# A change to a kernel

A Trainium2 kernel in Tile. Each change is traced through the code before it is run; then its result is given, and at the end why.

## The inputs

From the reference program:

~~~python
kernel_name = 'mk_seq_preln_d1_jaxref_r2_9c740d'
~~~

The reference program's inputs, by name, type and shape:

~~~text
L0_attn_x: float32 [8, 1024, 512]
L0_attn_W_DQ: float32 [512, 128]
L0_attn_W_UQ: float32 [128, 512]
L0_attn_W_QR: float32 [128, 256]
L0_attn_W_DKV: float32 [512, 128]
L0_attn_W_UK: float32 [128, 512]
L0_attn_W_UV: float32 [128, 512]
L0_attn_W_KR: float32 [512, 16]
L0_attn_W_O: float32 [512, 512]
L0_ffn_w_gate: float32 [1408, 512]
L0_ffn_w_up: float32 [1408, 512]
L0_ffn_w_down: float32 [512, 1408]
~~~

## The kernel

This version passes the check below.

~~~python
from collections import deque
from contextlib import ExitStack
import numpy as np
import concourse.bass as bass
import concourse.tile as tile
from concourse import mybir
from concourse.masks import make_identity
from concourse._compat import with_exitstack
F32 = mybir.dt.float32
U32 = mybir.dt.uint32
AF = mybir.ActivationFunctionType
ALU = mybir.AluOpType
AX = mybir.AxisListType
PSUM = bass.MemoryType.PSUM
P = 128
B, S, D = 8, 1024, 512
NH, DH, DR = 16, 32, 16
LAT = 128
FF = 1408
EPS = 1e-5
NQ = NH // 4
U = 512
NT = U // P
NDC = D // P
NFC = FF // P
BLK = 16
FCH = [(0, 512), (512, 512), (1024, 384)]
SM_SCALE = 1.0 / float(np.sqrt(np.float32(DH + DR)))
E_HI = float(np.exp(80.0 * SM_SCALE))
E_LO = float(np.exp(-80.0 * SM_SCALE))
EXP_MASK = 0x7F800000
MAGIC = 1.5 * 2.0**22
BELOW_ONE = 1.0 - 2.0**-24
@with_exitstack
def tile_mla_then_fp4_ffn(
    ctx: ExitStack,
    tc: tile.TileContext,
    x: bass.AP,
    w_dq: bass.AP,
    w_q: bass.AP,
    w_dkv: bass.AP,
    w_uk: bass.AP,
    w_uv: bass.AP,
    w_kr: bass.AP,
    w_o: bass.AP,
    w_gate: bass.AP,
    w_up: bass.AP,
    w_down: bass.AP,
    rope: bass.AP,
    fold: bass.AP,
    out: bass.AP,
):
    nc = tc.nc
    const = ctx.enter_context(tc.tile_pool(name="const", bufs=1))
    p1 = ctx.enter_context(tc.tile_pool(name="p1", bufs=1))
    p2 = ctx.enter_context(tc.tile_pool(name="p2", bufs=2))
    p3 = ctx.enter_context(tc.tile_pool(name="p3", bufs=3))
    p4 = ctx.enter_context(tc.tile_pool(name="p4", bufs=4))
    small = ctx.enter_context(tc.tile_pool(name="small", bufs=2))
    ps_sc = ctx.enter_context(tc.tile_pool(name="ps_sc", bufs=2, space=PSUM))
    ps_av = ctx.enter_context(tc.tile_pool(name="ps_av", bufs=1, space=PSUM))
    ps_t = ctx.enter_context(tc.tile_pool(name="ps_t", bufs=2, space=PSUM))
    ident = const.tile([P, P], F32, name="ident")
    make_identity(nc, ident)
    ones = const.tile([P, DH], F32, name="ones")
    nc.vector.memset(ones, 1.0)
    neg_half = const.tile([P, 1], F32, name="neg_half")
    nc.vector.memset(neg_half, -0.5)
    wdq = const.tile([P, NDC, LAT], F32, name="wdq")
    wdkv = const.tile([P, NDC, LAT], F32, name="wdkv")
    wkr = const.tile([P, NDC, 32], F32, name="wkr")
    wqc = const.tile([P, NH, DH], F32, name="wqc")
    wqr = const.tile([P, NH, DH], F32, name="wqr")
    wuk = const.tile([P, NH, DH], F32, name="wuk")
    wuv = const.tile([P, NH * DH], F32, name="wuv")
    wo = const.tile([P, NDC, D], F32, name="wo")
    rope_sb = const.tile([P, S], F32, name="rope_sb")
    fold_sb = const.tile([P, 4, 32], F32, name="fold_sb")
    wg_T = const.tile([P, NDC, FF], F32, name="wg_T")
    wu_T = const.tile([P, NDC, FF], F32, name="wu_T")
    wd_T = const.tile([P, NFC, D], F32, name="wd_T")
    def rows_of(u, t):
        b, hf = divmod(u, 2)
        r0 = hf * U + t * P
        return b, slice(r0, r0 + P)
    def load_x(u, t, pool, tag):
        b, rows = rows_of(u, t)
        xt = pool.tile([P, D], F32, tag=tag, name=f"{tag}_{u}_{t}")
        nc.sync.dma_start(out=xt, in_=x[b, rows, :])
        return xt
    ahead = {t: load_x(0, t, p2, "xl") for t in range(2)}
    nc.scalar.dma_start(out=wdkv, in_=w_dkv.rearrange("(c p) n -> p c n", p=P))
    nc.scalar.dma_start(out=wdq, in_=w_dq.rearrange("(c p) n -> p c n", p=P))
    nc.scalar.dma_start(out=wkr, in_=w_kr.rearrange("(c p) n -> p c n", p=P)[:, :, 32:64])
    for g in range(4):
        nc.scalar.dma_start(out=rope_sb[32 * g : 32 * g + 32, :], in_=rope[32:64, :])
        for k in range(4):
            nc.scalar.dma_start(out=fold_sb[32 * g : 32 * g + 32, k, :], in_=fold[32:64, 32:64])
    by_head = lambda w: w.rearrange("p (h n) -> p h n", n=64)
    nc.scalar.dma_start(out=wqc, in_=by_head(w_q)[:, :, 0:32])
    nc.scalar.dma_start(out=wqr, in_=by_head(w_q)[:, :, 32:64])
    nc.scalar.dma_start(out=wuk, in_=by_head(w_uk)[:, :, 0:32])
    nc.scalar.dma_start(out=wuv, in_=w_uv)
    nc.scalar.dma_start(out=wo, in_=w_o.rearrange("(c p) n -> p c n", p=P))
    def bank(name):
        return ps_t.tile([P, 512], F32, tag="t", name=name)
    def turn(src, dst, n):
        pt = bank("pt").rearrange("p (n k) -> p n k", k=P)
        for i in range(n):
            nc.tensor.transpose(pt[:, i, :], src[:, i * P : (i + 1) * P], ident)
        nc.scalar.copy(dst, pt[:, 0:n, :])
    def quantize(q, width):
        nb = width // BLK
        q3 = q.rearrange("p (b k) -> p b k", k=BLK)
        am = p1.tile([P, 88], F32, tag="am", name="am")[:, :nb]
        sc = p1.tile([P, 88], F32, tag="sc", name="sc")[:, :nb]
        rs = p1.tile([P, 88], F32, tag="rs", name="rs")[:, :nb]
        nc.vector.tensor_reduce(am, q3, AX.X, ALU.max, apply_absolute_value=True)
        nc.vector.tensor_scalar(sc, am, 1.0 / 6.0, None, ALU.mult)
        nc.vector.scalar_tensor_tensor(rs, sc, -4.0, am, ALU.mult, ALU.add)
        nc.vector.scalar_tensor_tensor(rs, sc, -2.0, rs, ALU.mult, ALU.add)
        nc.vector.scalar_tensor_tensor(sc, rs, 1.0 / 6.0, sc, ALU.mult, ALU.add)
        nc.vector.tensor_scalar(sc, sc, 1e-12, None, ALU.max)
        nc.vector.reciprocal(rs, sc)
        nc.vector.tensor_scalar(rs, rs, BELOW_ONE, None, ALU.mult)
        step = width if width <= 512 else width // 2
        for o in range(0, width, step):
            part, bl = q[:, o : o + step], slice(o // BLK, (o + step) // BLK)
            nbl = step // BLK
            part3 = part.rearrange("p (b k) -> p b k", k=BLK)
            m = p1.tile([P, FF // 2], F32, tag="m", name="m")[:, :step]
            nc.vector.tensor_tensor(
                part3, part3, rs[:, bl].unsqueeze(2).to_broadcast([P, nbl, BLK]), ALU.mult
            )
            nc.vector.tensor_scalar(
                m.bitcast(U32), part.bitcast(U32), EXP_MASK, None, ALU.bitwise_and
            )
            nc.vector.tensor_scalar(m, m, 1.0, MAGIC, ALU.max, ALU.mult)
            nc.vector.tensor_tensor(part, part, m, ALU.add)
            nc.vector.tensor_tensor(part, part, m, ALU.subtract)
            nc.vector.tensor_tensor(
                part3, part3, sc[:, bl].unsqueeze(2).to_broadcast([P, nbl, BLK]), ALU.mult
            )
    def weight_pieces():
        chunks = []
        for c in range(NFC):
            rows = slice(c * P, (c + 1) * P)
            chunks.append((w_gate[rows, :], wg_T[:, :, rows], D))
            chunks.append((w_up[rows, :], wu_T[:, :, rows], D))
        for c in range(NDC):
            rows = slice(c * P, (c + 1) * P)
            for off, width in FCH:
                f0 = off // P
                chunks.append(
                    (w_down[rows, off : off + width], wd_T[:, f0 : f0 + width // P, rows], width)
                )
        before = []
        def piece(chunk):
            if chunk is not None:
                src, dst, width = chunk
                raw = p2.tile([P, FF], F32, tag="h", name="wraw")[:, :width]
                nc.sync.dma_start(out=raw, in_=src)
                quantize(raw, width)
            if before:
                turn(*before.pop())
            if chunk is not None:
                before.append((raw, dst, width // P))
        return [(0.5, lambda c=c: piece(c)) for c in [*chunks, None]]
    def normed(src, dst):
        st = small.tile([P, 6], F32, tag="st", name="st")
        mv = small.tile([P, 2], F32, tag="mv", name="mv")
        ve = small.tile([P, 1], F32, tag="ve", name="ve")
        rstd = small.tile([P, 1], F32, tag="rstd", name="rstd")
        nc.vector.bn_stats(st, src)
        nc.vector.bn_aggr(mv, st)
        nc.vector.tensor_scalar(ve, mv[:, 1:2], EPS, None, ALU.add)
        nc.gpsimd.tensor_tensor(rstd, ve, neg_half, ALU.pow)
        nc.vector.tensor_scalar(dst, src, mv[:, 0:1], rstd, ALU.subtract, ALU.mult)
    proj = {}
    def project_pieces(u):
        hf = u % 2
        state = {}
        def norm(t):
            if t in ahead:
                xt = ahead.pop(t)
            else:
                xt = load_x(u, t, p2, "xl")
            normed(xt, xt)
            state[t] = xt
        def rows_turned(t):
            g, k = divmod(t, 2)
            if k == 0:
                state["xnT"] = p1.tile([P, NDC, 256], F32, tag="xnT", name=f"xnT_{u}_{g}")
            turn(state.pop(t), state["xnT"][:, :, k * P : (k + 1) * P], NDC)
        def latent(g):
            if g == 0:
                proj[u] = tuple(
                    pool.tile([P, U], F32, tag=tag, name=f"{tag}_{u}")
                    for pool, tag in ((p2, "cq"), (p2, "ckv"), (p3, "kr"))
                )
            cq, ckv, kr = proj[u]
            xnT = state["xnT"]
            cols = slice(g * 256, (g + 1) * 256)
            pr = bank("pr")
            for i in range(NDC):
                nc.tensor.matmul(
                    pr[32 * i : 32 * i + 32, :256],
                    lhsT=wkr[:, i, :],
                    rhs=xnT[:, i, :],
                    start=True,
                    stop=True,
                )
            krp = p1.tile([P, 256], F32, tag="krp", name="krp")
            tab = rope_sb[:, hf * U + g * 256 : hf * U + (g + 1) * 256]
            nc.vector.tensor_tensor(krp, pr[:, :256], tab, ALU.mult)
            for w, dst in ((wdkv, ckv), (wdq, cq)):
                pp = bank("pp")
                for i in range(NDC):
                    nc.tensor.matmul(
                        pp[:, :256],
                        lhsT=w[:, i, :],
                        rhs=xnT[:, i, :],
                        start=(i == 0),
                        stop=(i == NDC - 1),
                    )
                nc.scalar.copy(dst[:, cols], pp[:, :256])
            pf = bank("pf")
            nc.tensor.matmul(
                pf[:, :256], lhsT=fold_sb.rearrange("p a b -> p (a b)"), rhs=krp, start=True, stop=True
            )
            nc.scalar.copy(kr[:, cols], pf[:, :256])
        def piece(k):
            if k == 0:
                norm(0)
                norm(1)
            elif k in (1, 2):
                rows_turned(k - 1)
            elif k == 3:
                latent(0)
                norm(2)
                norm(3)
            elif k in (4, 5):
                rows_turned(k - 2)
            else:
                latent(1)
        cost = (0.0, 0.5, 0.5, 4.5, 0.5, 0.5, 4.5)
        return [(cost[k], lambda k=k: piece(k)) for k in range(7)]
    values = {}
    def project_v(u):
        _, ckv, _ = proj[u]
        v = p2.tile([P, NT, NH * DH], F32, tag="v", name=f"v_{u}")
        for t in range(NT):
            pv = bank("pv")
            nc.tensor.matmul(
                pv, lhsT=ckv[:, t * P : (t + 1) * P], rhs=wuv, start=True, stop=True
            )
            nc.scalar.copy(v[:, t, :], pv)
        values[u] = v
    keys = {}
    def project_quad(u, hq):
        b, hf = divmod(u, 2)
        cq, ckv, _ = proj[u]
        heads = slice(4 * hq, 4 * hq + 4)
        quad = lambda w: w[:, heads, :].rearrange("p h n -> p (h n)")
        pk = bank("pk")
        nc.tensor.matmul(pk, lhsT=quad(wuk), rhs=ckv, start=True, stop=True)
        if hf == 0:
            kT = p4.tile([P, U], F32, tag="kT0", name=f"kT0_{u}_{hq}")
        else:
            kT = p2.tile([P, U], F32, tag="kT1", name=f"kT1_{u}_{hq}")
        nc.scalar.copy(kT, pk)
        keys[u, hq] = kT
        pq = bank("pq")
        nc.tensor.matmul(pq, lhsT=quad(wqc), rhs=cq, start=True, stop=True)
        qc = p2.tile([P, U], F32, tag="qc", name=f"qc_{u}_{hq}")
        nc.scalar.copy(qc, pq)
        pr = bank("pqr")
        nc.tensor.matmul(pr, lhsT=quad(wqr), rhs=cq, start=True, stop=True)
        qr = p2.tile([P, U], F32, tag="qr", name=f"qr_{u}_{hq}")
        nc.vector.tensor_tensor(qr, pr, rope_sb[:, hf * U : (hf + 1) * U], ALU.mult)
        return qc, qr
    pending = deque()
    def flush(n):
        while len(pending) > n:
            pending.popleft()()
    def score_step(u, hq, j, qc, qr, acc, aT):
        b, hf = divmod(u, 2)
        first_q = max(0, j - 4 * hf)
        off = first_q * P
        uk = 2 * b + j // 4
        blk = slice((j % 4) * P, (j % 4 + 1) * P)
        pairs = [ps_sc.tile([P, 2, 512], F32, tag="sc", name="sc_ps") for _ in range(2)]
        for keys_T, q_T, begin in ((keys[uk, hq], qc, True), (proj[uk][2], qr, False)):
            for i in range(4):
                rows = slice(32 * i, 32 * i + 32)
                nc.tensor.matmul(
                    pairs[i // 2][:, i % 2, off:],
                    lhsT=keys_T[rows, blk],
                    rhs=q_T[rows, off:],
                    start=begin,
                    stop=not begin,
                    tile_position=(32 * i, 0),
                )
        weights = []
        for sc in pairs:
            pT = p4.tile([P, 2, 512], F32, tag="pT", name="pT")
            nc.scalar.activation(pT[:, :, off:], sc[:, :, off:], AF.Exp, scale=SM_SCALE)
            nc.vector.tensor_scalar(
                pT[:, :, off:], pT[:, :, off:], E_HI, E_LO, ALU.min, ALU.max
            )
            if j >= 4 * hf:
                diag = pT[:, :, off : off + P]
                nc.gpsimd.affine_select(
                    out=diag,
                    in_=diag,
                    pattern=[[0, 2], [1, P]],
                    compare_op=ALU.is_ge,
                    fill=0.0,
                    base=0,
                    channel_multiplier=-1,
                )
            weights.append(pT)
        last = j == 4 * hf + 3
        def weigh():
            v = values[uk]
            if j == 0:
                acc.extend(
                    ps_av.tile([P, U], F32, tag=tag, name=tag) for tag in ("num", "den")
                )
            num, den = acc
            for dst, own in ((num, True), (den, False)):
                for i in range(4):
                    h = 4 * hq + i
                    nc.tensor.matmul(
                        dst[32 * i : 32 * i + 32, off:],
                        lhsT=v[:, j % 4, h * DH : (h + 1) * DH] if own else ones,
                        rhs=weights[i // 2][:, i % 2, off:],
                        start=(j == 0),
                        stop=last,
                        skip_group_check=True,
                    )
            if last:
                rc = p1.tile([P, FF // 2], F32, tag="m", name="rc")[:, :U]
                nc.vector.reciprocal(rc, den)
                nc.vector.tensor_tensor(aT, num, rc, ALU.mult)
        pending.append(weigh)
    fillers = deque()
    quads = {}
    def attention(u):
        hf = u % 2
        nj = 4 * hf + 4
        widths = [U - max(0, j - 4 * hf) * P for j in range(nj)]
        whole, spent = NQ * sum(widths), 0
        total, gone = sum(c for c, _ in fillers), 0.0
        aTs = []
        for hq in range(NQ):
            qc, qr = quads.pop((u, hq))
            acc = []
            aT = p4.tile([P, U], F32, tag="aT", name=f"aT_{u}_{hq}")
            aTs.append(aT)
            for j in range(nj):
                score_step(u, hq, j, qc, qr, acc, aT)
                flush(1)
                if hq == 0 and j == 0:
                    project_v(u)
                if j == nj // 2 - 1 and hq + 1 < NQ:
                    quads[u, hq + 1] = project_quad(u, hq + 1)
                spent += widths[j]
                while fillers and gone * whole < total * spent:
                    c, run = fillers.popleft()
                    run()
                    gone += c
        return aTs
    def attention_out(u, t, aTs, xr):
        po = bank("po")
        for i in range(NQ):
            nc.tensor.matmul(
                po,
                lhsT=aTs[i][:, t * P : (t + 1) * P],
                rhs=wo[:, i, :],
                start=(i == 0),
                stop=(i == NQ - 1),
            )
        nc.vector.tensor_tensor(xr, po, xr, ALU.add)
    def ffn_pieces(u, aTs):
        xs, ys, hs = {}, {}, {}
        def out_proj(t):
            xs[t] = load_x(u, t, p4, "xr")
            attention_out(u, t, aTs, xs[t])
        def begin(t):
            y = p1.tile([P, D], F32, tag="y", name="y")
            normed(xs[t], y)
            quantize(y, D)
            ys[t] = y
        def hidden(t, w, off, width):
            pg = bank("pg")[:, :width]
            for i in range(NDC):
                nc.tensor.matmul(
                    pg,
                    lhsT=ys[t][:, i, :],
                    rhs=w[:, i, off : off + width],
                    start=(i == 0),
                    stop=(i == NDC - 1),
                )
            return pg
        def gate(t, k):
            if k == 0:
                yT = p1.tile([P, NDC, P], F32, tag="yT", name="yT")
                turn(ys[t], yT, NDC)
                ys[t] = yT
                hs[t] = p2.tile([P, FF], F32, tag="h", name="h")
            off, width = FCH[k]
            nc.scalar.copy(hs[t][:, off : off + width], hidden(t, wg_T, off, width))
            if k == 2:
                nc.scalar.activation(hs[t], hs[t], AF.Silu)
        def up(t, k):
            off, width = FCH[k]
            h = hs[t][:, off : off + width]
            nc.vector.tensor_tensor(h, hidden(t, wu_T, off, width), h, ALU.mult)
            if k == 2:
                quantize(hs[t], FF)
        def down(t):
            h = hs.pop(t)
            hT = p1.tile([P, NFC, P], F32, tag="hT", name="hT")
            for off, width in FCH:
                f0, n = off // P, width // P
                turn(h[:, off : off + width], hT[:, f0 : f0 + n, :], n)
            pd = bank("pd")
            for i in range(NFC):
                nc.tensor.matmul(
                    pd, lhsT=hT[:, i, :], rhs=wd_T[:, i, :], start=(i == 0), stop=(i == NFC - 1)
                )
            xt = xs.pop(t)
            nc.vector.tensor_tensor(xt, pd, xt, ALU.add)
            b, rows = rows_of(u, t)
            nc.sync.dma_start(out=out[b, rows, :], in_=xt)
        outs = [(1.8, lambda t=t: out_proj(t)) for t in range(NT)]
        outs.append((0.0, lambda: begin(0)))
        body = []
        for t in range(NT):
            for k in range(3):
                body.append((1.7 + (0.5 if k == 0 else 0.0), lambda t=t, k=k: gate(t, k)))
            if t + 1 < NT:
                body.append((0.0, lambda t=t: begin(t + 1)))
            for k in range(3):
                body.append((1.7, lambda t=t, k=k: up(t, k)))
            if t > 0:
                body.append((6.2, lambda t=t: down(t - 1)))
        return outs, body, [(6.2, lambda: down(NT - 1))]
    n_units = 2 * B
    def first_quad(u):
        quads[u, 0] = project_quad(u, 0)
    for _, run in project_pieces(0):
        run()
    first_quad(0)
    for u in range(n_units):
        more = u + 1 < n_units
        ahead_pieces = project_pieces(u + 1) if more else []
        next_quad = [(2.6, lambda u=u: first_quad(u + 1))] if more else []
        if u == 0:
            fillers.extend([*ahead_pieces, *next_quad, *weight_pieces()])
        else:
            outs, body, tail = ffn_pieces(u - 1, aTs)
            fillers.extend([*ahead_pieces[:4], *outs, *ahead_pieces[4:6], *body])
            fillers.extend([*ahead_pieces[6:], *next_quad, *tail])
        aTs = attention(u)
        while fillers:
            fillers.popleft()[1]()
    flush(0)
    outs, body, tail = ffn_pieces(n_units - 1, aTs)
    for _, run in [*outs, *body, *tail]:
        run()
def _rope_table():
    f = np.float32
    inv = f(10000.0) ** (-np.arange(0, DR, 2, dtype=f) / f(DR))
    ang = np.arange(S, dtype=f)[:, None] * inv.astype(f)
    cos, sin = np.cos(ang).T, np.sin(ang).T
    table = np.ones((2, 64, S), f)
    table[:, 32:48] = np.repeat(cos, 2, axis=0)
    table[:, 48:64:2] = -sin
    table[:, 49:64:2] = sin
    return np.ascontiguousarray(table.reshape(P, S))
def _fold():
    m = np.zeros((P, P), np.float32)
    for h in (32, 96):
        for i in range(DR):
            for r in (0, DR):
                for c in (0, DR):
                    m[h + r + i, h + c + i] = 1.0
    return m
def _swapped(w):
    r, n = w.shape
    return w.reshape(r, n // 2, 2)[:, :, ::-1].reshape(r, n)
def kernel(**inputs):
    import concourse.bacc as _bacc
    from concourse.bass_utils import run_bass_kernel_spmd as _run
    a = {k: np.asarray(v) for k, v in inputs.items()}
    w_qr, w_kr = a["L0_attn_W_QR"], a["L0_attn_W_KR"]
    heads = lambda w, d: w.reshape(LAT, NH, d)
    w_q = np.concatenate(
        [heads(a["L0_attn_W_UQ"], DH), heads(w_qr, DR), heads(_swapped(w_qr), DR)], axis=2
    ).reshape(LAT, NH * 64)
    uk = heads(a["L0_attn_W_UK"], DH)
    w_uk = np.concatenate([uk, np.zeros_like(uk)], axis=2).reshape(LAT, NH * 64)
    one = np.concatenate([np.zeros((D, 32), w_kr.dtype), w_kr, _swapped(w_kr)], axis=1)
    w_kr2 = np.concatenate([one, one], axis=1)
    given = [
        ("x", a["L0_attn_x"]),
        ("w_dq", a["L0_attn_W_DQ"]),
        ("w_q", w_q),
        ("w_dkv", a["L0_attn_W_DKV"]),
        ("w_uk", w_uk),
        ("w_uv", a["L0_attn_W_UV"]),
        ("w_kr", w_kr2),
        ("w_o", a["L0_attn_W_O"]),
        ("w_gate", a["L0_ffn_w_gate"]),
        ("w_up", a["L0_ffn_w_up"]),
        ("w_down", a["L0_ffn_w_down"]),
        ("rope", _rope_table()),
        ("fold", _fold()),
    ]
    nc = _bacc.Bacc("TRN2", target_bir_lowering=False, num_devices=1)
    arrays, args = {}, []
    for name, v in given:
        v = np.ascontiguousarray(v)
        arrays[f"in_{name}_dram"] = v
        args.append(
            nc.dram_tensor(
                f"in_{name}_dram", v.shape, mybir.dt.from_np(v.dtype), kind="ExternalInput"
            ).ap()
        )
    args.append(nc.dram_tensor("out_0_dram", (B, S, D), F32, kind="ExternalOutput").ap())
    with tile.TileContext(nc) as tc:
        tile_mla_then_fp4_ffn(tc, *args)
    r = _run(nc, [arrays], core_ids=[0])
    return r.results[0]["out_0_dram"]
~~~

## The check

Each version is built for the chip and then run in the instruction-level simulator with its race detector on. The run must end, and the outputs must be finite and agree with the reference within bounds. A version can fail by a data race, a semaphore race, a deadlock, NaN or inf, wrong values, a read of memory that it has not written, or a refusal by the build. The simulator fills memory that was never written with NaN and refuses most reads of bytes that still belong to an earlier tile. Tile gives a tile its slot at its first write; tiles of one tag take their slots in the order in which the code first writes them, while other ready work may be reordered; a deadlock over slots is found when the kernel is built. The race detector takes semaphore waits and drains, with what follows from them, as order. Queue order serves between TensorE's matmuls and transposes, except in the row-tile case below; on another engine it does not order a compute instruction's write after an earlier compute instruction's read, whatever the distance. It also counts as data races, when nothing orders them, two engines on one PSUM bank and 32-partition quadrant, reads included; two matmuls from different row tiles of one tiling mode into one bank and quadrant; and two Pool instructions in which different Q7 cores both read or both write the same 16 partitions, the cores being counted from each operand's start partition. A wait on an engine's compute instruction covers its earlier compute instructions. Most reads of SBUF or PSUM bytes last written under another tensor's name are refused, padding included.

## Change 1, to the kernel above

~~~diff
--- before.py
+++ after.py
@@ -57,9 +57,12 @@
     p3 = ctx.enter_context(tc.tile_pool(name="p3", bufs=3))
     p4 = ctx.enter_context(tc.tile_pool(name="p4", bufs=4))
     small = ctx.enter_context(tc.tile_pool(name="small", bufs=2))
-    ps_sc = ctx.enter_context(tc.tile_pool(name="ps_sc", bufs=2, space=PSUM))
+    ps_sc = ctx.enter_context(tc.tile_pool(name="ps_sc", bufs=1, space=PSUM))
     ps_av = ctx.enter_context(tc.tile_pool(name="ps_av", bufs=1, space=PSUM))
     ps_t = ctx.enter_context(tc.tile_pool(name="ps_t", bufs=2, space=PSUM))
+    dram = ctx.enter_context(
+        tc.tile_pool(name="dram", bufs=2 * B * NT, space=bass.MemoryType.DRAM)
+    )
     ident = const.tile([P, P], F32, name="ident")
     make_identity(nc, ident)
     ones = const.tile([P, DH], F32, name="ones")
@@ -88,7 +91,7 @@
         xt = pool.tile([P, D], F32, tag=tag, name=f"{tag}_{u}_{t}")
         nc.sync.dma_start(out=xt, in_=x[b, rows, :])
         return xt
-    ahead = {t: load_x(0, t, p2, "xl") for t in range(2)}
+    ahead = {t: load_x(0, t, p3, "xl") for t in range(2)}
     nc.scalar.dma_start(out=wdkv, in_=w_dkv.rearrange("(c p) n -> p c n", p=P))
     nc.scalar.dma_start(out=wdq, in_=w_dq.rearrange("(c p) n -> p c n", p=P))
     nc.scalar.dma_start(out=wkr, in_=w_kr.rearrange("(c p) n -> p c n", p=P)[:, :, 32:64])
@@ -184,7 +187,7 @@
             if t in ahead:
                 xt = ahead.pop(t)
             else:
-                xt = load_x(u, t, p2, "xl")
+                xt = load_x(u, t, p3, "xl")
             normed(xt, xt)
             state[t] = xt
         def rows_turned(t):
@@ -289,12 +292,12 @@
         off = first_q * P
         uk = 2 * b + j // 4
         blk = slice((j % 4) * P, (j % 4 + 1) * P)
-        pairs = [ps_sc.tile([P, 2, 512], F32, tag="sc", name="sc_ps") for _ in range(2)]
+        sc = ps_sc.tile([P, 4, 512], F32, tag="sc", name="sc_ps")
         for keys_T, q_T, begin in ((keys[uk, hq], qc, True), (proj[uk][2], qr, False)):
             for i in range(4):
                 rows = slice(32 * i, 32 * i + 32)
                 nc.tensor.matmul(
-                    pairs[i // 2][:, i % 2, off:],
+                    sc[:, i, off:],
                     lhsT=keys_T[rows, blk],
                     rhs=q_T[rows, off:],
                     start=begin,
@@ -302,9 +305,11 @@
                     tile_position=(32 * i, 0),
                 )
         weights = []
-        for sc in pairs:
+        for k in range(2):
             pT = p4.tile([P, 2, 512], F32, tag="pT", name="pT")
-            nc.scalar.activation(pT[:, :, off:], sc[:, :, off:], AF.Exp, scale=SM_SCALE)
+            nc.scalar.activation(
+                pT[:, :, off:], sc[:, 2 * k : 2 * k + 2, off:], AF.Exp, scale=SM_SCALE
+            )
             nc.vector.tensor_scalar(
                 pT[:, :, off:], pT[:, :, off:], E_HI, E_LO, ALU.min, ALU.max
             )
@@ -371,7 +376,9 @@
                     run()
                     gone += c
         return aTs
-    def attention_out(u, t, aTs, xr):
+    mids = {}
+    def out_proj(u, t, aTs):
+        xt = load_x(u, t, p3, "xl")
         po = bank("po")
         for i in range(NQ):
             nc.tensor.matmul(
@@ -381,95 +388,123 @@
                 start=(i == 0),
                 stop=(i == NQ - 1),
             )
-        nc.vector.tensor_tensor(xr, po, xr, ALU.add)
-    def ffn_pieces(u, aTs):
-        xs, ys, hs = {}, {}, {}
-        def out_proj(t):
-            xs[t] = load_x(u, t, p4, "xr")
-            attention_out(u, t, aTs, xs[t])
-        def begin(t):
-            y = p1.tile([P, D], F32, tag="y", name="y")
-            normed(xs[t], y)
-            quantize(y, D)
-            ys[t] = y
-        def hidden(t, w, off, width):
-            pg = bank("pg")[:, :width]
-            for i in range(NDC):
-                nc.tensor.matmul(
-                    pg,
-                    lhsT=ys[t][:, i, :],
-                    rhs=w[:, i, off : off + width],
-                    start=(i == 0),
-                    stop=(i == NDC - 1),
-                )
-            return pg
-        def gate(t, k):
-            if k == 0:
-                yT = p1.tile([P, NDC, P], F32, tag="yT", name="yT")
-                turn(ys[t], yT, NDC)
-                ys[t] = yT
-                hs[t] = p2.tile([P, FF], F32, tag="h", name="h")
-            off, width = FCH[k]
-            nc.scalar.copy(hs[t][:, off : off + width], hidden(t, wg_T, off, width))
-            if k == 2:
-                nc.scalar.activation(hs[t], hs[t], AF.Silu)
-        def up(t, k):
-            off, width = FCH[k]
-            h = hs[t][:, off : off + width]
-            nc.vector.tensor_tensor(h, hidden(t, wu_T, off, width), h, ALU.mult)
-            if k == 2:
-                quantize(hs[t], FF)
-        def down(t):
-            h = hs.pop(t)
-            hT = p1.tile([P, NFC, P], F32, tag="hT", name="hT")
-            for off, width in FCH:
-                f0, n = off // P, width // P
-                turn(h[:, off : off + width], hT[:, f0 : f0 + n, :], n)
-            pd = bank("pd")
-            for i in range(NFC):
-                nc.tensor.matmul(
-                    pd, lhsT=hT[:, i, :], rhs=wd_T[:, i, :], start=(i == 0), stop=(i == NFC - 1)
-                )
-            xt = xs.pop(t)
-            nc.vector.tensor_tensor(xt, pd, xt, ALU.add)
-            b, rows = rows_of(u, t)
-            nc.sync.dma_start(out=out[b, rows, :], in_=xt)
-        outs = [(1.8, lambda t=t: out_proj(t)) for t in range(NT)]
-        outs.append((0.0, lambda: begin(0)))
-        body = []
-        for t in range(NT):
+        nc.vector.tensor_tensor(xt, po, xt, ALU.add)
+        mid = dram.tile([P, D], F32, tag="mid", name=f"mid_{u}_{t}")
+        nc.sync.dma_start(out=mid, in_=xt)
+        mids[u, t] = mid
+    tiles = [(u, t) for u in range(2 * B) for t in range(NT)]
+    xs, ys, hs = {}, {}, {}
+    def begin(n):
+        xr = p3.tile([P, D], F32, tag="xr", name=f"xr_{n}")
+        nc.sync.dma_start(out=xr, in_=mids.pop(tiles[n]))
+        y = p1.tile([P, D], F32, tag="y", name="y")
+        normed(xr, y)
+        quantize(y, D)
+        xs[n], ys[n] = xr, y
+    def hidden(n, w, off, width):
+        pg = bank("pg")[:, :width]
+        for i in range(NDC):
+            nc.tensor.matmul(
+                pg,
+                lhsT=ys[n][:, i, :],
+                rhs=w[:, i, off : off + width],
+                start=(i == 0),
+                stop=(i == NDC - 1),
+            )
+        return pg
+    def gate(n, k):
+        if k == 0:
+            yT = p1.tile([P, NDC, P], F32, tag="yT", name="yT")
+            turn(ys[n], yT, NDC)
+            ys[n] = yT
+            hs[n] = p2.tile([P, FF], F32, tag="h", name="h")
+        off, width = FCH[k]
+        nc.scalar.copy(hs[n][:, off : off + width], hidden(n, wg_T, off, width))
+        if k == 2:
+            nc.scalar.activation(hs[n], hs[n], AF.Silu)
+    def up(n, k):
+        off, width = FCH[k]
+        h = hs[n][:, off : off + width]
+        nc.vector.tensor_tensor(h, hidden(n, wu_T, off, width), h, ALU.mult)
+        if k == 2:
+            ys.pop(n)
+            quantize(hs[n], FF)
+    def down(n):
+        h = hs.pop(n)
+        hT = p1.tile([P, NFC, P], F32, tag="hT", name="hT")
+        for off, width in FCH:
+            f0, c = off // P, width // P
+            turn(h[:, off : off + width], hT[:, f0 : f0 + c, :], c)
+        pd = bank("pd")
+        for i in range(NFC):
+            nc.tensor.matmul(
+                pd, lhsT=hT[:, i, :], rhs=wd_T[:, i, :], start=(i == 0), stop=(i == NFC - 1)
+            )
+        xt = xs.pop(n)
+        nc.vector.tensor_tensor(xt, pd, xt, ALU.add)
+        u, t = tiles[n]
+        b, rows = rows_of(u, t)
+        nc.sync.dma_start(out=out[b, rows, :], in_=xt)
+    def ffn_pieces():
+        last = len(tiles) - 1
+        yield 0.0, 0, lambda: begin(0)
+        for n in range(last + 1):
             for k in range(3):
-                body.append((1.7 + (0.5 if k == 0 else 0.0), lambda t=t, k=k: gate(t, k)))
-            if t + 1 < NT:
-                body.append((0.0, lambda t=t: begin(t + 1)))
+                yield 2.2 if k == 0 else 1.7, n, lambda n=n, k=k: gate(n, k)
+            if n < last:
+                yield 0.0, n + 1, lambda n=n: begin(n + 1)
             for k in range(3):
-                body.append((1.7, lambda t=t, k=k: up(t, k)))
-            if t > 0:
-                body.append((6.2, lambda t=t: down(t - 1)))
-        return outs, body, [(6.2, lambda: down(NT - 1))]
+                yield 1.7, n, lambda n=n, k=k: up(n, k)
+            if n > 0:
+                yield 6.2, n, lambda n=n: down(n - 1)
+        yield 6.2, last, lambda: down(last)
+    ffn = deque(ffn_pieces())
     n_units = 2 * B
     def first_quad(u):
         quads[u, 0] = project_quad(u, 0)
+    def merged(own, other):
+        own, other = deque(own), deque(other)
+        whole = [max(1e-9, sum(c for c, _ in x)) for x in (own, other)]
+        gone = [0.0, 0.0]
+        while own or other:
+            k = 0 if own and (not other or gone[0] * whole[1] <= gone[1] * whole[0]) else 1
+            c, run = (own, other)[k].popleft()
+            gone[k] += c
+            yield c, run
+    FIRST = 2
+    weight_work = weight_pieces()
+    share = len(weight_work) // 3
     for _, run in project_pieces(0):
         run()
     first_quad(0)
     for u in range(n_units):
-        more = u + 1 < n_units
-        ahead_pieces = project_pieces(u + 1) if more else []
-        next_quad = [(2.6, lambda u=u: first_quad(u + 1))] if more else []
-        if u == 0:
-            fillers.extend([*ahead_pieces, *next_quad, *weight_pieces()])
+        own = []
+        ahead_pieces = project_pieces(u + 1) if u + 1 < n_units else []
+        own.extend(ahead_pieces[:4])
+        if u > 0:
+            own.extend((1.8, lambda t=t, aTs=aTs: out_proj(u - 1, t, aTs)) for t in range(NT))
+        own.extend(ahead_pieces[4:])
+        if ahead_pieces:
+            own.append((2.6, lambda: first_quad(u + 1)))
+        if u < FIRST:
+            take = weight_work[:share] if u == 0 else weight_work[share:]
         else:
-            outs, body, tail = ffn_pieces(u - 1, aTs)
-            fillers.extend([*ahead_pieces[:4], *outs, *ahead_pieces[4:6], *body])
-            fillers.extend([*ahead_pieces[6:], *next_quad, *tail])
+            left = sum((13, 5)[v % 2 == 0] for v in range(u, n_units))
+            budget = sum(c for c, _, _ in ffn) * (13, 5)[u % 2 == 0] / left
+            take = []
+            while ffn and budget > 0 and ffn[0][1] < NT * (u - 1):
+                c, _, run = ffn.popleft()
+                budget -= c
+                take.append((c, run))
+        fillers.extend(merged(own, take))
         aTs = attention(u)
         while fillers:
             fillers.popleft()[1]()
     flush(0)
-    outs, body, tail = ffn_pieces(n_units - 1, aTs)
-    for _, run in [*outs, *body, *tail]:
-        run()
+    for t in range(NT):
+        out_proj(n_units - 1, t, aTs)
+    while ffn:
+        ffn.popleft()[2]()
 def _rope_table():
     f = np.float32
     inv = f(10000.0) ** (-np.arange(0, DR, 2, dtype=f) / f(DR))
~~~

### Trace

1. The diff, hunk by hunk.
   - Pools: `ps_sc` goes from 2 bufs to 1, and a DRAM pool for `mid` is added.
   - `load_x` users: tag `xl` moves from `p2` to `p3`, so from 2 slots to 3.
   - `score_step`: two tiles of two banks become one `[P, 4, 512]` tile. The exps read `2*k : 2*k+2`.
   - `out_proj`: it loads x under tag `xl`, adds `po`, and stores to a DRAM `mid`.
   - FFN: one global stream over 64 tiles. `begin` reloads `mid` into `xr`, which moves from `p4` to `p3`.
   - Driver: `merged(own, take)` interleaves projection and `out_proj` pieces with weight or FFN pieces in proportion to cost.

2. PSUM. The `sc` tile is 4 × 2 KiB, or 4 banks. `num` and `den` take 2 and tag `t` takes 2, which makes 8 of 8. Row tile i writes only bank i through `sc[:, i, off:]`, so no two row tiles share a bank. Each exp reads two banks and all four are read within the step, so the next `sc` tile waits only on work coded earlier. The single buffer costs overlap and nothing more.

3. SBUF bytes per partition, small tiles padded to 32.
   - `const`: 93,856. The three FFN weights are 67,584 of it.
   - `p1`: 1,056 + 2,816 + 4,096 + 1,024 + 2,048 + 2,048 + 5,632 = 18,720.
   - `p2` without `xl`: 24,064 × 2 = 48,128.
   - `p3` with `kr`, `xl`, `xr`: 6,144 × 3 = 18,432.
   - `p4` with `kT0`, `pT`, `aT`: 8,192 × 4 = 32,768.
   - `small`: 256.

   The sum is 212,160. The old sum is the same, since `xl` adds 2,048 and `xr` gives back 2,048. The Trainium skill's SBUF page leaves about 208 KiB, or 212,992 bytes, so it fits.

4. Tag `xl`. After `norm(2); norm(3)` two slots are held until `rows_turned(2)` and `rows_turned(3)`, which come after the four `out_proj` pieces in `own`. Do those four starve? Slots come from a free pool, and each `out_proj` finishes with its tile (load, add, store), so they take turns on the third slot. This closes.

5. DRAM `mid`. `mids[u, t] = mid` is written by `dma_start(out=mid, in_=xt)` and read by `begin` under the same tile, so the dependency is tracked. The guard `ffn[0][1] < NT * (u - 1)` admits only tiles of units up to u-2, whose `out_proj` pieces were drained in the preceding unit. No `KeyError` follows.

6. Closures. `aTs=aTs` is bound at `own.extend`, before `aTs = attention(u)`. `u` is read late, but fillers are drained within the same trip. Both are sound.

7. Tag `aT`, `p4`, 4 slots. Every `out_proj(u-1, t)` reads all four `aTs`, so none of them is released until `out_proj(u-1, 3)`. `aT_u_0` is the fifth tile, first written by `nc.vector.tensor_tensor(aT, num, rc, ALU.mult)`. Where do the four `out_proj` pieces now fall against that write?

   In the old code at u = 1 the outs ended at a filler cost of 5.5 + 7.2 = 12.7. The total was about 88, and a quarter of that is about 22, so all were coded before the head-quad boundary.

8. New code, u = 1, by hand. `own` costs 0 + 0.5 + 0.5 + 4.5 + 7.2 + 0.5 + 0.5 + 4.5 + 2.6 = 20.8. `weight_work` has 22 + 12 + 1 = 35 pieces and `share` is 11, so unit 1 takes 24 pieces at 0.5, or 12.0. The total is 32.8.

   Widths are 5 × 512 + 384 + 256 + 128 = 3,328 per quad, and whole is 13,312. At the end of `hq = 0` the target is 32.8 / 4 = 8.2.

   The merge order is piece 0, piece 1 (own 0.5), weight (0.5), piece 2 (own 1.0), weight (1.0), piece 3 (own 5.5), then weights up to 3.5, since 3.5 × 20.8 = 72.8 is the first product to reach 5.5 × 12 = 66. The loop stops at cost 5.5 + 3.0 = 8.5, with no `out_proj` emitted.

9. Next comes `score_step(1, 1, 0)`, and `flush(1)` emits the last `weigh` of `hq = 0`: `reciprocal(rc, den)`, then the write of `aT_1_0`. After it the fillers go on: a weight piece (3.5), `out_proj(0, 0)` (own 7.3), two weight pieces (4.0, 4.5, because 7.3 × 12 = 87.6), then `out_proj(0, 1)`, and so on. All four `out_proj` pieces are coded after the write that waits for them.

10. Could reordering rescue this by running the `out_proj` pieces early? `aT_1_0` is not one of their inputs, so the question is their slots. `rc` is a tile of tag `m` in `p1`, with one slot. Once written it keeps that slot until the `aT_1_0` multiply reads it. Every later `quantize` writes `m` in the same slot, and its first write must come after that of `rc`.

    The weight piece at 3.5 therefore stalls inside `quantize(raw, width)` at the first write of `m`. The piece at 4.0 runs `turn(*before.pop())` on that same raw, so its `pt`, a `bank` tile of tag `t`, cannot be written. `po` of `out_proj(0, 1)` has tag `t` too and is coded later, so its first write must follow that `pt`.

11. The cycle: the `aT_1_0` write needs a slot released by `out_proj(0, 1..3)`; those need tag `t` past `pt`; `pt` needs the quantized raw; `quantize` needs `m`; `m` is held by `rc` until the `aT_1_0` write. `out_proj(0, 0)` alone can get through, and it frees no `aT`. No choice among ready instructions breaks this, since each link is a data dependency or the fixed first-write order of one tag.

12. Remaining places. `xr` has 3 slots, while `begin(n + 1)` comes before `down(n - 1)`, which holds exactly n-1, n and n+1. `h` has 2 slots; `gate(n + 1, 0)` follows `down(n - 1)`, so two are live. Both close.

13. Weighing. Space, banks, names and the DRAM round trip hold. The interleave delays the `out_proj` pieces past the first `aT` write of the next unit, and the single `m` slot closes a cycle through tag `t` at u = 1. It is certain on every schedule and would be found while the kernel is built, before any value exists. The forecast is a deadlock.

Verdict before the run: it deadlocks (chance of passing: 5 in 100).

### Result

The version deadlocked.

~~~text
DeadlockException: Deadlock detected!
Tile num_1673 (needed by I-1675, InstMatmult from kernel.py::339) is waiting for a slot of tag 'num' (without tag= or offset=, a tile's tag is its name) of pool 'ps_av' (bufs=1); all of that tag's slots are held by num_1250.
Tile wraw_1732 (needed by I-1733, InstDMACopy from kernel.py::165) is waiting for a slot of tag 'h' of pool 'p2' (bufs=2); all of that tag's slots are held by wraw_1622, wraw_1706.
Tile aT_1_0_1134 (needed by I-1621, InstTensorTensor from kernel.py::350) is waiting for a slot of tag 'aT' of pool 'p4' (bufs=4); all of that tag's slots are held by aT_0_0_263, aT_0_1_485, aT_0_2_768, aT_0_3_912.
Tile sc_1709 (needed by I-1712, InstTensorScalarPtr from kernel.py::122) is waiting for a slot of tag 'sc' (without tag= or offset=, a tile's tag is its name) of pool 'p1' (bufs=1); all of that tag's slots are held by sc_1625.
Tile m_1635 (needed by I-1637, InstTensorScalarPtr from kernel.py::138) is waiting for a slot of tag 'm' (without tag= or offset=, a tile's tag is its name) of pool 'p1' (bufs=1); all of that tag's slots are held by rc_1619.
Tile xl_0_2_1905 (needed by I-1906, InstDMACopy from kernel.py::92) is waiting for a slot of tag 'xl' of pool 'p3' (bufs=3); all of that tag's slots are held by xl_0_1_1758, xl_2_2_1311, xl_2_3_1322.
Tile sc_ps_1768 (needed by I-1769, InstMatmult from kernel.py::299) is waiting for a slot of tag 'sc' of pool 'ps_sc' (bufs=1); all of that tag's slots are held by sc_ps_1683.
Tile pT_1692 (needed by I-1693, InstActivation from kernel.py::310) is waiting for a slot of tag 'pT' (without tag= or offset=, a tile's tag is its name) of pool 'p4' (bufs=4); all of that tag's slots are held by pT_1605, pT_1608, pT_1667, pT_1670.
If the tiles on a line above must be live at the same time, raise bufs= for their tag or give some of them another tag.
  line 568, in kernel: with tile.TileContext(nc) as tc:
~~~

## Trying a fix

Step 11 found this cycle, with step 8's arithmetic: `aT_1_0_1134` waits on `aT_0_0_263` to `aT_0_3_912`, and `m_1635` on `rc_1619`. Every `out_proj` piece must be coded before that `aT` write; with about 700 bytes left, four more 2,048-byte `aT` slots cannot fit.

~~~diff
--- before.py
+++ after.py
@@ -483,5 +483,5 @@
         own.extend(ahead_pieces[:4])
         if u > 0:
-            own.extend((1.8, lambda t=t, aTs=aTs: out_proj(u - 1, t, aTs)) for t in range(NT))
+            fillers.extend((1.8, lambda t=t, aTs=aTs: out_proj(u - 1, t, aTs)) for t in range(NT))
         own.extend(ahead_pieces[4:])
         if ahead_pieces:
~~~

The four pieces now head `fillers`, outside `merged`. At u = 1 the fourth starts at cost 5.4, below the quarter of 8.2; later totals are larger. Tag `xl` holds at most three tiles, and `first_quad` still falls past 80 percent, within the last quad. No space is added. The DRAM round trip has not yet been run, so a hidden fault there is the remaining risk. Chance of passing: 88 in 100.

The patched version passed the check.

The run confirms that with the four `out_proj` pieces at the head of `fillers` the build ends and the outputs agree, with the DRAM round trip included; the patched version was not run on a chip. It cures the cycle. The try's "must" is stricter than the rule: `out_proj(0, 0)` was coded after the `aT_1_0` write and could still finish. A piece coded after that write is stuck only when it needs something that the blocked write holds up. The patch gives up the interleaving of those four pieces with the weight or FFN pieces; they now also come ahead of the next unit's first projection pieces. The same line serves each later unit, so no second place needs mending.

## Why change 1 failed

The deciding rule is in the check: Tile gives a slot at the first write, and tiles of one tag are first written in code order. A tag is therefore safe when the last reader of an old tile is coded before the write that needs its slot and is not itself held up. Before the change `outs` ended at 12.7, ahead of 22.1, a quarter of 88.4, so `aT` was free in time.

On a chip. The build stops while the instructions are being ordered, so no program exists and nothing reaches a chip.

The trace in hindsight. The forecast of a deadlock was right. Steps 8 to 11 decided it, and their counts hold. The last sentence of step 11 leaves out one kind of link: the waits for `aT` and for `m` are waits for slots still in use. The message bears out the `aT` and `m` links; it also fits a finished `out_proj(0, 0)`, whose `xl` tile is no longer among those held. The link from `pt` to `po` in step 10 fits the message but is not named in it. The patched version shows that the space, PSUM and DRAM round trip of steps 2, 3 and 5 pass the check.

To carry over. When a change reorders interleaved pieces, count at which point of the loop the last reader of each full tag is coded against the first write that needs its slot. Where the reader comes later, see which slots the blocked write keeps held meanwhile, and whether the reader needs one of them or must follow, in some tag's first-write order, a tile that does.
